# A change to a kernel

A Trainium2 kernel in Tile for eight cores. Each change is traced through the code before it is run; then its result is given, and at the end why.

## The inputs

From the reference program:

~~~python
kernel_name = 'mk_adaln_ffn_d1_seqx_r4_7fd389'
~~~

The reference program's inputs, by name, type and shape, before any split over the cores:

~~~text
x: bfloat16 [16, 256, 512]
cond_2048: bfloat16 [16, 512]
L0_cond_Wq: bfloat16 [256, 256]
L0_cond_Wk: bfloat16 [256, 256]
L0_cond_Wv: bfloat16 [256, 256]
L0_cond_b: bfloat16 [1]
L0_ffn_w_gate_up: bfloat16 [4096, 512]
L0_ffn_w_proj: bfloat16 [512, 2048]
~~~

## The kernel

This version passes the check below.

~~~python
import concourse.tile as tile
import concourse.bass as bass
from concourse import mybir
from concourse.masks import make_identity
BF = mybir.dt.bfloat16
F32 = mybir.dt.float32
I32 = mybir.dt.int32
U16 = mybir.dt.uint16
AF = mybir.ActivationFunctionType
ALU = mybir.AluOpType
AX = mybir.AxisListType
GROUP = [list(range(8))]
EPS = 1.1920928955078125e-07
SAFE = 300.0
def input_shard_spec():
    c = ("core_a", "core_b", "hbm")
    return {
        "x": (c, None, None),
        "cond_2048": (c, None),
        "L0_ffn_w_gate_up": (c, None),
        "L0_ffn_w_proj": (None, c),
    }
def kernel(tc, ins, outs):
    nc = tc.nc
    out = outs[0]
    x, cond = ins["x"], ins["cond_2048"]
    with tc.sbuf_pool(name="cs", bufs=1) as cs, \
         tc.sbuf_pool(name="wk", bufs=2) as wk, \
         tc.psum_pool(name="ps3", bufs=1) as ps3, \
         tc.psum_pool(name="ps1", bufs=2) as ps1, \
         tc.psum_pool(name="psV", bufs=1) as psV, \
         tc.psum_pool(name="psG", bufs=2) as psG, \
         tc.manual_schedule():
        wqkv = cs.tile([128, 3, 2, 256], BF, name="wqkv")
        xt = cs.tile([128, 4, 512], BF, name="xt")
        wg = cs.tile([128, 3072], BF, name="wg")
        mr = cs.tile([2, 512], BF, name="mr")
        xr = x[:, :, :].rearrange("b (k p) t -> p b k t", p=128)
        wsrc = ins["L0_ffn_w_gate_up"][:, :].rearrange("(a p) d -> p a d", p=128)
        wdst = wg[:, 0:2048].rearrange("p (a d) -> p a d", a=4)
        nc.scalar.dma_start(out=wqkv[:, 1, 0], in_=ins["L0_cond_Wk"][0:128, :])
        nc.scalar.dma_start(out=mr[:], in_=cond[:, :])
        nc.sync.dma_start(out=wqkv[:, 0, 0], in_=ins["L0_cond_Wq"][0:128, :])
        nc.sync.dma_start(out=xt[:, 0:2], in_=xr[:, 0])
        nc.sync.dma_start(out=wdst[:, 0:2], in_=wsrc[:, 0:2])
        for i, n in enumerate(("L0_cond_Wq", "L0_cond_Wk")):
            nc.sync.dma_start(out=wqkv[:, i, 1], in_=ins[n][128:256, :])
        nc.sync.dma_start(out=wqkv[:, 2], in_=ins["L0_cond_Wv"][:, :].rearrange("(a p) c -> p a c", p=128))
        nc.sync.dma_start(out=wdst[:, 2:4], in_=wsrc[:, 2:4])
        nc.sync.dma_start(out=xt[:, 2:4], in_=xr[:, 1])
        nc.sync.dma_start(out=wg[:, 2048:3072].rearrange("p (a d) -> p a d", a=4),
                          in_=ins["L0_ffn_w_proj"][:, :].rearrange("(a p) d -> p a d", p=128))
        warm = cs.tile([128, 512], BF, name="warm")
        nc.vector.memset(warm[:], 0.0)
        one = cs.tile([128, 1], F32, name="one")
        nc.vector.memset(one[:], 1.0)
        ones_bf = cs.tile([128, 1], BF, name="ones_bf")
        nc.vector.memset(ones_bf[:], 1.0)
        mhalf = cs.tile([128, 1], F32, name="mhalf")
        nc.vector.memset(mhalf[:], -0.5)
        tdum = cs.tile([128, 1], F32, name="tdum")
        nc.scalar.activation(tdum[:], one[:], AF.Exp)
        ident = cs.tile([128, 128], BF, name="ident")
        make_identity(nc, ident[:])
        pidx = cs.tile([128, 1], I32, name="pidx")
        nc.gpsimd.iota(pidx[:], pattern=[[0, 1]], base=0, channel_multiplier=1)
        jidx = cs.tile([128, 128], I32, name="jidx")
        nc.gpsimd.iota(jidx[:], pattern=[[1, 128]], base=0, channel_multiplier=0)
        ph = cs.tile([128, 1], I32, name="ph")
        nc.vector.tensor_scalar(ph[:], pidx[:], 4, None, op0=ALU.arith_shift_right)
        par = cs.tile([128, 1], I32, name="par")
        nc.vector.tensor_scalar(par[:], ph[:], 1, None, op0=ALU.bitwise_and)
        jh = cs.tile([128, 128], I32, name="jh")
        nc.vector.tensor_scalar(jh[:], jidx[:], 4, None, op0=ALU.arith_shift_right)
        phf = cs.tile([128, 1], F32, name="phf")
        nc.vector.tensor_copy(phf[:], ph[:])
        eo = cs.tile([128, 2], F32, name="eo")
        nc.vector.tensor_scalar(eo[:, 0:1], par[:], 0, None, op0=ALU.is_equal)
        nc.vector.tensor_scalar(eo[:, 1:2], par[:], 1, None, op0=ALU.is_equal)
        bdiag = cs.tile([128, 128], F32, name="bdiag")
        nc.vector.tensor_scalar(bdiag[:], jh[:], phf[:, 0:1], None, op0=ALU.is_equal)
        b64 = cs.tile([128, 128], BF, name="b64")
        nc.vector.memset(b64[:], 0.0)
        nc.vector.memset(b64[0:64, 0:64], 1.0)
        nc.vector.memset(b64[64:128, 64:128], 1.0)
        ones2 = cs.tile([2, 128], BF, name="ones2")
        nc.vector.memset(ones2[:], 1.0)
        ones_sq = cs.tile([128, 128], BF, name="ones_sq")
        nc.gpsimd.memset(ones_sq[:], 1.0)
        gall = cs.tile([128, 4], F32, name="gall")
        qmx = cs.tile([128, 4], F32, name="qmx")
        kmx = cs.tile([128, 4], F32, name="kmx")
        idf2 = cs.tile([2, 2], F32, name="idf2")
        nc.vector.tensor_copy(idf2[:], ident[0:2, 0:2])
        wps = ps3.tile([128, 3, 512], F32, name="wps", tag="t3")
        for _ in range(7):
            nc.tensor.matmul(wps[:, 0], warm[:, 0:128], warm[:], start=True, stop=True)
        def warm_pe(n, pool, tag):
            d = pool.tile([128, 512], F32, name="warmps", tag=tag)
            for _ in range(n):
                nc.tensor.matmul(d[:], warm[:, 0:128], warm[:], start=True, stop=True)
        wT = cs.tile([128, 3, 2, 256], BF, name="wT")
        def wtrans(parts, pool, tag, copy):
            tp = pool.tile([128, len(parts), 2, 128], BF, name="tp", tag=tag)
            for n, (i, ob) in enumerate(parts):
                for cb in range(2):
                    nc.tensor.transpose(tp[:, n, cb], wqkv[:, i, ob, cb * 128:(cb + 1) * 128], ident[:])
            (i, ob), (j, ob2) = parts[0], parts[-1]
            if i == j:
                dst = wT[:, i].rearrange("p c (o f) -> p o c f", o=2)[:, ob:ob2 + 1]
            else:
                dst = wT[:, i:j + 1, :, ob * 128:(ob + 1) * 128]
            if copy is nc.scalar:
                nc.scalar.copy(dst, tp[:])
            else:
                copy.tensor_copy(dst, tp[:])
        mcol = cs.tile([128, 10], F32, name="mcol")
        eff = cs.tile([2, 512], BF, name="eff")
        gd = cs.tile([2, 2], BF, name="gd")
        ge = cs.tile([128, 2, 2], F32, name="ge")
        def mask_a():
            a0 = cs.tile([2, 512], F32, name="a0")
            mm = cs.tile([2, 1], F32, name="mm")
            am = cs.tile([2, 1], F32, name="am")
            gv = cs.tile([2, 1], F32, name="gv")
            nc.vector.tensor_reduce(out=mm[:], in_=mr[:], op=ALU.max, axis=AX.X)
            nc.vector.tensor_scalar(am[:], mm[:], -1.0, 1.0, op0=ALU.mult, op1=ALU.add)
            nc.vector.tensor_scalar(gv[:], am[:], 0.0, None, op0=ALU.is_equal)
            nc.vector.tensor_scalar(gd[:], ident[0:2, 0:2], gv[:, 0:1], None, op0=ALU.mult)
            nc.vector.tensor_scalar(a0[:], mr[:], -1.0, 1.0, op0=ALU.mult, op1=ALU.add)
            nc.vector.tensor_scalar(eff[:], a0[:], am[:, 0:1], None, op0=ALU.is_equal)
        qs, ks, vs, yT = {}, {}, {}, {}
        BV = dict(pool=psV, tag="v")
        BG = dict(pool=psG, tag="g")
        qst = {}
        def qk_mm(c, i, pool=psG, tag="g"):
            b, ob = divmod(c, 2)
            osl = slice(ob * 128, ob * 128 + 128)
            qp = pool.tile([128, 512], F32, name="qk"[i] + "p", tag=tag)
            for cb in range(2):
                nc.tensor.matmul(qp[:], wT[:, i, cb, osl], xt[:, 2 * b + cb], start=cb == 0, stop=cb == 1)
            return qp
        def rmax(out, in_):
            nc.vector.tensor_reduce(out=out, in_=in_, op=ALU.max, axis=AX.X, apply_absolute_value=True)
        def gq(c):
            return mcol[:, 8 + c // 2:9 + c // 2]
        def q_part(c, bank):
            qp = qk_mm(c, 0, **bank)
            qs[c] = cs.tile([128, 512], BF, name=f"qt{c}")
            if c > 2:
                nc.scalar.copy(qs[c][:], qp[:])
            else:
                nc.vector.tensor_copy(qs[c][:], qp[:])
        kps, krs = {}, {}
        def k_mm(c, bank):
            kps[c] = qk_mm(c, 1, **bank)
        def k_evac(c):
            kp = kps[c]
            ke = cs.tile([128, 2, 512], BF, name=f"ke{c}")
            kr = cs.tile([128, 512], BF, name=f"kr{c}")
            if c > 2:
                nc.scalar.activation(kr[:], kp[:], AF.Copy, scale=gq(c))
            else:
                nc.vector.tensor_scalar(kr[:], kp[:], gq(c), None, op0=ALU.mult)
            for p in range(2):
                nc.gpsimd.tensor_scalar(ke[:, p], kr[:], eo[:, p:p + 1], None, op0=ALU.mult)
            ks[c], krs[c] = ke, kr
        def k_part(c, bank):
            k_mm(c, bank)
            k_evac(c)
        def q_max(c):
            rmax(qmx[:, c:c + 1], qs[c][:])
        def k_max(c):
            rmax(kmx[:, c:c + 1], krs[c][:] if c else ks[c][:].rearrange("p a t -> p (a t)"))
        def qkv_first():
            mps = psV.tile([128, 8], F32, name="mps", tag="v")
            qp = qk_mm(0, 0)
            gps = ps1.tile([128, 2], F32, name="gps", tag="t1")
            nc.tensor.matmul(gps[:], ones2[:], gd[:], start=True, stop=True)
            kp = qk_mm(0, 1)
            for kb in range(4):
                nc.tensor.matmul(mps[:, 2 * kb:2 * kb + 2], eff[:, kb * 128:(kb + 1) * 128], ident[0:2, 0:2],
                                 start=True, stop=True)
            qt = cs.tile([128, 512], BF, name="qt0")
            ke = cs.tile([128, 2, 512], BF, name="ke0")
            qs[0], ks[0] = qt, ke
            nc.scalar.copy(qt[:], qp[:])
            nc.vector.tensor_tensor(ge[:], eo[:].unsqueeze(1).broadcast_to([128, 2, 2]),
                                    gps[:].unsqueeze(2).broadcast_to([128, 2, 2]), op=ALU.mult)
            for p, lo, hi in ((0, 0, 128), (0, 128, 512), (1, 0, 512)):
                nc.vector.tensor_scalar(ke[:, p, lo:hi], kp[:, lo:hi], ge[:, 0, p:p + 1], None, op0=ALU.mult)
                if lo == 0 and p == 0:
                    nc.scalar.copy(mcol[:, 0:8], mps[:])
                    nc.scalar.copy(mcol[:, 8:10], gps[:])
        fl = cs.tile([128, 16], F32, name="fl")
        fl_all = cs.tile([128, 8, 16], F32, name="fl_all")
        unsafe = cs.tile([128, 1], I32, name="unsafe")
        okc = cs.tile([128, 1], BF, name="okc")
        qk = cs.tile([128, 4], F32, name="qk")
        def flag_qk():
            nc.vector.tensor_mul(qk[:], qmx[:], kmx[:])
        def flag_rows():
            bp = psV.tile([128, 4], F32, name="bp", tag="v")
            nc.tensor.matmul(bp[:], bdiag[:], qk[:], start=True, stop=True)
            nc.vector.tensor_scalar(gall[:], bp[:], SAFE, None, op0=ALU.is_le)
            oks = cs.tile([128, 1], F32, name="oks")
            nc.vector.tensor_reduce(out=oks[:], in_=gall[:], op=ALU.add, axis=AX.X)
            nc.vector.tensor_copy(okc[:], oks[:])
        def flag():
            n = psV.tile([128, 1], F32, name="nsafe", tag="v")
            nc.tensor.matmul(n[:], ones_sq[:], okc[:], start=True, stop=True)
            nc.vector.tensor_scalar(fl[:], n[:].broadcast_to([128, 16]), 511.5, None, op0=ALU.is_lt)
            with tc.collective(replica_groups=GROUP, shared_outs=[fl_all[:]], sems=1) as cc:
                inc = cc.remote_dma_broadcast_einops(fl_all[:], fl[:], remote_sem=cc.sems[0],
                                                     repeat="R p f -> S p R f")
                cc.wait_inc(cc.sems[0], inc, acquire=[fl_all[:]])
        def flag_any():
            nc.vector.tensor_reduce(out=unsafe[:], in_=fl_all[:, :, 0], op=ALU.max, axis=AX.X)
        def vproj(b, h, pool=psG, tag="g"):
            if h == 0:
                va = cs.tile([128, 4, 16, 17], BF, name=f"va{b}")
                vs[b] = va
                nc.gpsimd.tensor_copy(va[:, :, :, 16],
                                      mcol[:, b:8:2].unsqueeze(2).broadcast_to([128, 4, 16]))
            va = vs[b]
            vp = pool.tile([128, 2, 16, 16], F32, name="vp", tag=tag)
            for j in range(2):
                tb = 2 * h + j
                for cb in range(2):
                    nc.tensor.matmul(vp[:, j].rearrange("p a d -> p (a d)"),
                                     xt[:, 2 * b + cb, tb * 128:(tb + 1) * 128], wT[:, 2, cb],
                                     start=cb == 0, stop=cb == 1)
            nc.vector.tensor_tensor(va[:, 2 * h:2 * h + 2, :, 0:16], vp[:],
                                    mcol[:, 4 * h + b:4 * h + b + 3:2].unsqueeze(2).unsqueeze(3)
                                    .broadcast_to([128, 2, 16, 16]), op=ALU.mult)
        sc, pt = {}, {}
        def scores(k):
            c, pr, kb = k // 8, (k % 8) // 4, k % 4
            t3 = ps3.tile([128, 3, 512], F32, name="t3")
            t1 = ps1.tile([128, 512], F32, name="t1")
            for i in range(4):
                r = 32 * i
                nc.tensor.matmul(t3[:, i] if i < 3 else t1[:], ks[c][r:r + 32, pr, kb * 128:(kb + 1) * 128],
                                 qs[c][r:r + 32], start=True, stop=True)
            sc[k] = (t3, t1)
        def exp_a(k):
            p = wk.tile([128, 4, 512], BF, name="p", bufs=9)
            nc.scalar.activation(p[:, 0:3], sc[k][0][:], AF.Exp, scale=0.25)
            pt[k] = p
        def exp_b(k):
            nc.scalar.activation(pt[k][:, 3], sc[k][1][:], AF.Exp, scale=0.25)
        pvt = {}
        def pv_head(c, pr, i):
            b, ob = divmod(c, 2)
            if i == 0:
                pvt[c, pr] = psV.tile([128, 4, 4, 17], F32, name="pv", tag="v")
            pv = pvt[c, pr]
            k0 = 8 * c + 4 * pr
            for qb in range(4):
                for kb in range(4):
                    nc.tensor.matmul(pv[:, qb, i], pt[k0 + kb][:, i, qb * 128:(qb + 1) * 128],
                                     vs[b][:, kb, 8 * ob + 2 * i + pr], start=kb == 0, stop=kb == 3)
            if i == 3:
                if pr == 0:
                    yT[c] = cs.tile([128, 4, 2, 64], BF, name=f"y{c}")
                y = yT[c]
                rc = wk.tile([128, 4, 4], F32, name="rc")
                nc.vector.reciprocal(rc[:], pv[:, :, :, 16])
                nc.vector.tensor_tensor(y[:, :, pr].rearrange("p q (h d) -> p q h d", d=16),
                                        pv[:, :, :, 0:16], rc[:].unsqueeze(3).broadcast_to([128, 4, 4, 16]),
                                        op=ALU.mult)
        def exact_attention(c):
            b, ob = divmod(c, 2)
            kp = qk_mm(c, 1, **BV)
            mx = wk.tile([128, 4, 512], BF, name="mx", tag="p", bufs=9)
            kx, qh, px, pxt = (mx[:, n] for n in range(4))
            nc.vector.tensor_scalar(kx, kp[:], gq(c), None, op0=ALU.mult)
            bias = wk.tile([2, 512], BF, name="bias", bufs=1)
            nc.vector.tensor_scalar(bias[:], eff[:], -1.0, 1e30, op0=ALU.add, op1=ALU.mult)
            sel = wk.tile([2, 128], BF, name="sel", bufs=1)
            nc.vector.tensor_scalar(sel[:], ones2[:], idf2[:, b:b + 1], None, op0=ALU.mult)
            yf = yT[c][:].rearrange("p q e d -> p (q e d)")
            vf = vs[b][:].rearrange("p k h d -> p k (h d)")
            with tc.For_i(0, 32, 1) as it:
                h, qb = it // 4, it % 4
                nc.vector.tensor_scalar(qh, qs[c][:], bdiag[:, bass.ds(h * 16, 1)], None, op0=ALU.mult)
                sp = psV.tile([128, 512], F32, name="sx", tag="v")
                nc.tensor.matmul(sp[:], qh[:, bass.ds(qb * 128, 128)], kx, start=True, stop=False)
                nc.tensor.matmul(sp[:], sel[:], bias[:], start=False, stop=True)
                nm = wk.tile([128, 1], F32, name="nm", bufs=1)
                nc.vector.tensor_reduce(out=nm[:], in_=sp[:], op=ALU.max, axis=AX.X)
                nc.vector.tensor_scalar(nm[:], nm[:], -0.25, None, op0=ALU.mult)
                nc.scalar.activation(px, sp[:], AF.Exp, bias=nm[:, 0:1], scale=0.25)
                tp = psV.tile([128, 512], BF, name="pxt", tag="v")
                for kb in range(4):
                    nc.tensor.transpose(tp[:, kb * 128:(kb + 1) * 128], px[:, kb * 128:(kb + 1) * 128], ident[:])
                nc.vector.tensor_copy(pxt, tp[:])
                pv = psV.tile([128, 17], F32, name="pvx", tag="v")
                for kb in range(4):
                    nc.tensor.matmul(pv[:], pxt[:, kb * 128:(kb + 1) * 128],
                                     vf[:, kb, bass.ds(h * 17 + 136 * ob, 17)], start=kb == 0, stop=kb == 3)
                rc = wk.tile([128, 1], F32, name="rcx", bufs=1)
                nc.vector.reciprocal(rc[:], pv[:, 16:17])
                nc.vector.tensor_scalar(yf[:, bass.ds(qb * 128 + (h % 2) * 64 + (h // 2) * 16, 16)], pv[:, 0:16],
                                        rc[:, 0:1], None, op0=ALU.mult)
        def exact_ffn(c):
            yc = yT[c][:].rearrange("p q e (i d) -> p q i e d", d=16)
            with tc.For_i(0, 8, 1) as t:
                for n in range(2):
                    wf = WA[n][:].rearrange("p r f -> p (r f)")
                    gu = psV.tile([128, 2, 128], F32, name="gux", tag="v")
                    for i in range(2):
                        for kb in range(4):
                            o = (t // 2) * 1024 + (t % 2) * 128 + (4096 * i + 256 * kb)
                            nc.tensor.matmul(gu[:, i], wf[:, bass.ds(o, 128)], yc[:, kb], start=kb == 0, stop=kb == 3)
                    th = wk.tile([128, 256], BF, name="tanh", bufs=3)[:, 0:128]
                    nc.scalar.activation(th, gu[:, 0], AF.Tanh)
                    sl = wk.tile([128, 256], BF, name="sl", bufs=3)[:, 0:128]
                    nc.vector.scalar_tensor_tensor(sl, th, 1.0, gu[:, 0], op0=ALU.add, op1=ALU.mult)
                    hd = hT[c][:, bass.ds(8 * n + t, 1)].rearrange("p j f -> p (j f)")
                    h2 = h2T[c][:, bass.ds(8 * n + t, 1)].rearrange("p j f -> p (j f)")
                    nc.vector.tensor_tensor(hd, sl, gu[:, 1], op=ALU.mult)
                    nc.vector.tensor_tensor(h2, hd, hd, op=ALU.mult)
        WA = [cs.tile([128, 8, 1024], BF, name=f"WA{i}") for i in range(3)]
        wst = {}
        def w_load(i, evac, pool=psG, tag="g"):
            tp = pool.tile([128, 1024], BF, name="tpw", tag=tag)
            for j in range(8):
                if i < 2:
                    src = wg[:, (2 * i + j % 2) * 512 + (j // 2) * 128:][:, 0:128]
                else:
                    src = wg[:, 2048 + (j % 4) * 256 + (j // 4) * 128:][:, 0:128]
                nc.tensor.transpose(tp[:, j * 128:(j + 1) * 128], src, ident[:])
            raw = wk.tile([128, 1024], BF, name="wraw")
            ab = wk.tile([128, 1024], BF, name="wabs")
            wst[i] = [raw, ab]
            if evac == "act":
                nc.scalar.copy(raw[:], tp[:])
            else:
                nc.vector.tensor_copy(raw[:], tp[:])
                w_abs(i)
        def w_abs(i):
            raw, ab = wst[i]
            nc.vector.tensor_scalar(ab[:].bitcast(U16), raw[:].bitcast(U16), 0x7FFF, None, op0=ALU.bitwise_and)
        def w_scale(i, j, pool=psG, tag="g"):
            raw, ab = wst[i][0:2]
            if j == 0:
                wst[i].append(wk.tile([128, 1024], BF, name="whalf"))
            half = wst[i][2]
            sp = pool.tile([128, 512], F32, name="sp", tag=tag)
            nc.tensor.matmul(sp[:], b64[:], ab[:, j * 512:(j + 1) * 512], start=True, stop=True)
            nc.vector.tensor_scalar(half[:, j * 512:(j + 1) * 512], sp[:], 1.0 / 128.0, 0.5e-8,
                                    op0=ALU.mult, op1=ALU.max)
        def w_gt(i):
            raw, ab, half = wst[i]
            nc.vector.tensor_tensor(ab[:], ab[:], half[:], op=ALU.is_gt)
        def w_sign(i):
            raw, ab, half = wst[i]
            nc.vector.tensor_scalar(raw[:].bitcast(U16), raw[:].bitcast(U16), 0x8000, None, op0=ALU.bitwise_and)
            nc.vector.tensor_tensor(raw[:].bitcast(U16), raw[:].bitcast(U16), half[:].bitcast(U16),
                                    op=ALU.bitwise_or)
        def w_send(i, eng):
            raw, ab, half = wst[i]
            mine = cs.tile([128, 1024], BF, name=f"mine{i}")
            eng.tensor_tensor(mine[:], raw[:], ab[:], op=ALU.mult)
            with tc.collective(replica_groups=GROUP, shared_outs=[WA[i][:]], sems=1) as cc:
                inc = cc.remote_dma_broadcast_einops(WA[i][:], mine[:], remote_sem=cc.sems[0],
                                                     repeat="R p f -> S p R f")
                cc.wait_inc(cc.sems[0], inc, acquire=[WA[i][:]])
        hT, h2T, gut = {}, {}, {}
        HBS = ((0, 1, 4, 5), (8, 9, 12, 13), (2, 3, 6, 7), (10, 11, 14, 15))
        def gu_mm(hc, u, tail=False, bank=None):
            c, pr = divmod(hc, 2)
            if pr == 0 and u == 0 and c not in hT:
                hT[c] = wk.tile([128, 16, 128], BF, name="h")
                h2T[c] = wk.tile([128, 16, 128], BF, name="h2")
            if bank:
                gt = bank["pool"].tile([128, 512], F32, name="gux", tag=bank["tag"])
            elif tail and u % 2:
                gt = ps1.tile([128, 512], F32, name="gu1", tag="t1")
            else:
                gt = psG.tile([128, 512], F32, name="gu", tag="g")
            gu = gt[:].rearrange("p (a f) -> p a f", a=8)
            ysl = yT[c][:, :, pr]
            for i in range(8):
                hb = HBS[u][i % 4]
                r = hb // 4 + (4 if i >= 4 else 0)
                wv = WA[(hb % 4) // 2][:, r].rearrange("p (k f) -> p k f", k=4)
                for kb in range(4):
                    nc.tensor.matmul(gu[:, i], wv[:, kb, (hb % 2) * 128:(hb % 2) * 128 + 128], ysl[:, kb],
                                     start=kb == 0, stop=kb == 3)
            gut[hc, u] = gu
        def gu_act(hc, u, last=False):
            c, pr = divmod(hc, 2)
            gu = gut[hc, u]
            th = wk.tile([128, 256], BF, name="tanh", bufs=3)[:].rearrange("p (a f) -> p a f", a=4)
            nc.scalar.activation(th, gu[:, 0:4], AF.Tanh)
            sl = wk.tile([128, 256], BF, name="sl", bufs=3)[:].rearrange("p (a f) -> p a f", a=4)
            nc.vector.scalar_tensor_tensor(sl, th, 1.0, gu[:, 0:4], op0=ALU.add, op1=ALU.mult)
            hd = hT[c][:, 4 * u:4 * u + 4].rearrange("p j (i e d) -> p j i e d", e=2, d=16)[:, :, :, pr]
            h2d = h2T[c][:, 4 * u:4 * u + 4].rearrange("p j (i e d) -> p j i e d", e=2, d=16)[:, :, :, pr]
            nc.vector.tensor_tensor(hd, sl.rearrange("p j (i d) -> p j i d", d=16),
                                    gu[:, 4:8].rearrange("p j (i d) -> p j i d", d=16), op=ALU.mult)
            (nc.vector if last else nc.gpsimd).tensor_tensor(h2d, hd, hd, op=ALU.mult)
        ppt, invt, sst = {}, {}, {}
        def sumsq(c, lo=0, hi=16, tail=False):
            if lo == 0:
                sst[c] = (ps1 if tail else psV).tile([128, 1], F32, name="ss", tag="t1" if tail else "v")
            ss = sst[c]
            for hb in range(lo, hi):
                nc.tensor.matmul(ss[:], h2T[c][:, hb], ones_bf[:], start=hb == 0, stop=hb == 15)
            if hi == 16:
                v = wk.tile([128, 1], F32, name="v")
                nc.vector.tensor_scalar(v[:], ss[:], 0.25 / 2048.0, EPS / 16.0, op0=ALU.mult, op1=ALU.add)
                if c not in invt:
                    invt[c] = cs.tile([128, 1], F32, name=f"inv{c}")
                nc.gpsimd.tensor_tensor(invt[c][:], v[:], mhalf[:], op=ALU.pow)
        def proj(c, lo, hi, d0, d1, pool=None, tag="v"):
            if lo == 0:
                ppt[c, d0] = (pool or psV).tile([128, d1 - d0], F32, name="pp", tag=tag)[:]
            for j in range(lo, hi):
                hb = HBS[j // 4][j % 4]
                o = (hb % 2) * 512
                nc.tensor.matmul(ppt[c, d0], hT[c][:, j], WA[2][:, hb // 2, o + d0:o + d1],
                                 start=j == 0, stop=j == 15)
        ot, evt = {}, {}
        def scale_res(c, d0, d1):
            if c not in ot:
                ot[c] = cs.tile([128, 512], BF, name=f"o{c}")
            nc.vector.scalar_tensor_tensor(ot[c][:, d0:d1], ppt[c, d0], invt[c][:, 0:1], xt[:, c, d0:d1],
                                           op0=ALU.mult, op1=ALU.add)
        def projq(c, q):
            proj(c, 0, 16, q * 128, q * 128 + 128)
            scale_res(c, q * 128, q * 128 + 128)
        def store(c, d0, d1):
            b, ob = divmod(c, 2)
            dst = out[:, ob * 128:(ob + 1) * 128, d0:d1].rearrange("(r b) p t -> b p r t", b=2)
            nc.sync.dma_start(out=dst[b], in_=evt[c, d0][:])
        def bcast(cc, i, c, d0, d1):
            return cc.remote_dma_broadcast_einops(evt[c, d0][:], ot[c][:, d0:d1], remote_sem=cc.sems[i],
                                                  repeat="R p f -> S p R f")
        def new_every(c, d0=0, d1=512):
            if (c, d0) not in evt:
                evt[c, d0] = cs.tile([128, 8, d1 - d0], BF, name=f"every{c}_{d0}")
            return evt[c, d0][:]
        def send(c):
            with tc.collective(replica_groups=GROUP, shared_outs=[new_every(c)], sems=1) as cc:
                inc = bcast(cc, 0, c, 0, 512)
                cc.wait_inc(cc.sems[0], inc, acquire=[evt[c, 0][:]])
            store(c, 0, 512)
        mask_a()
        wtrans([(0, 0)], psG, "g", nc.scalar)
        wtrans([(1, 0)], psG, "g", nc.scalar)
        for _ in range(1):
            nc.tensor.matmul(wps[:, 1], warm[:, 0:128], warm[:], start=True, stop=True)
        qkv_first()
        scores(0)
        exp_a(0)
        w_load(0, "dve")
        wtrans([(2, 0), (2, 1)], psV, "v", nc.scalar)
        exp_b(0)
        fill = {k: [] for k in range(64)}
        post = {k: [] for k in range(64)}
        def at(k, fn, *a, **kw):
            fill[k].append((fn, a, kw))
        at(1, warm_pe, 2, **BV)
        at(2, warm_pe, 2, **BV)
        at(4, warm_pe, 2, **BG)
        at(0, w_scale, 0, 0)
        at(0, w_scale, 0, 1)
        at(0, vproj, 0, 0)
        at(0, vproj, 0, 1)
        at(0, w_gt, 0)
        at(0, w_sign, 0)
        at(0, w_send, 0, nc.vector)
        at(1, w_load, 1, "dve")
        at(2, wtrans, [(0, 1), (1, 1)], psV, "v", nc.vector)
        at(3, w_scale, 1, 0)
        at(3, w_scale, 1, 1)
        at(3, w_gt, 1)
        at(3, w_sign, 1)
        at(3, w_send, 1, nc.vector)
        at(4, q_part, 1, BG)
        at(4, k_mm, 1, BG)
        at(4, k_evac, 1)
        at(6, w_load, 2, "dve", **BV)
        at(7, w_scale, 2, 0, **BV)
        at(9, w_scale, 2, 1, **BV)
        at(9, w_gt, 2)
        at(10, q_part, 2, BV)
        at(10, w_sign, 2)
        at(10, w_send, 2, nc.gpsimd)
        at(11, k_part, 2, BV)
        at(13, vproj, 1, 0, **BV)
        at(15, vproj, 1, 1, **BV)
        at(14, q_part, 3, BV)
        at(19, k_part, 3, BV)
        at(22, flag_rows)
        at(23, flag)
        for c in range(2):
            at(8 * c + 17, sumsq, c)
        bg = {k: fill[k] for k in fill}
        fill = {k: [] for k in range(64)}
        for hc in range(8):
            c, pr = divmod(hc, 2)
            at(4 * hc + 4, pv_head, c, pr, 2)
            at(4 * hc + 4, pv_head, c, pr, 3)
        for k in range(40):
            fill[k].extend(bg[k])
        late = []
        for hc in range(8):
            for u in range(4):
                k = 4 * hc + 6 + u
                if k < 32:
                    at(k, gu_mm, hc, u)
                    post[k + 1].append((hc, u))
                else:
                    late.append((hc, u))
        for k, fn, c in ((9, q_max, 0), (10, q_max, 1), (12, k_max, 0), (13, k_max, 1), (14, q_max, 2), (15, k_max, 2),
                         (19, q_max, 3), (20, k_max, 3)):
            at(k, fn, c)
        at(20, flag_qk)
        for c in range(3):
            for q, k in enumerate((17, 18, 21, 22)):
                if c < 2:
                    at(8 * c + k, projq, c, q)
        def exact_all():
            with tc.If(nc.values_load(unsafe[0:1, 0:1], min_val=0, max_val=1) == 1):
                for d in (hT, h2T):
                    hx = wk.tile([128, 4, 512], BF, name="hx", tag="p", bufs=9)
                    for c in range(4):
                        d[c] = hx[:].rearrange("p a (b t) -> p (a b) t", b=4)
                for c in range(4):
                    exact_attention(c)
                    exact_ffn(c)
                    sumsq(c)
                    proj(c, 0, 16, 0, 512)
                    scale_res(c, 0, 512)
                    if c == 3:
                        evt[c, 0] = evt[0, 0]
                    send(c)
        at(23, send, 0)
        at(30, flag_any)
        at(31, send, 1)
        at(31, sumsq, 2)
        at(31, projq, 2, 0)
        for hc in range(8):
            c, pr = divmod(hc, 2)
            at(4 * hc + 3, pv_head, c, pr, 0)
            at(4 * hc + 3, pv_head, c, pr, 1)
        for k in range(32):
            if k:
                exp_a(k)
                for cu in post[k]:
                    gu_act(*cu)
                exp_b(k)
            if k < 31:
                scores(k + 1)
            for fn, a, kw in fill[k]:
                fn(*a, **kw)
        for cu in post[32]:
            gu_act(*cu)
        for fn, a, kw in fill[32]:
            fn(*a, **kw)
        parts = ((2, 0, 512), (3, 0, 256), (3, 256, 512))
        with tc.collective(replica_groups=GROUP, shared_outs=[new_every(*p) for p in parts], sems=3) as cc:
            for q in range(1, 4):
                pool, tag = ((psG, "g"), (ps1, "t1"), (psV, "v"))[q - 1]
                proj(2, 0, 16, q * 128, q * 128 + 128, pool, tag)
                scale_res(2, q * 128, q * 128 + 128)
            inc = bcast(cc, 0, *parts[0])
            cc.wait_inc(cc.sems[0], inc, acquire=[evt[2, 0][:]])
            store(*parts[0])
            prev = None
            for j, (hc, u) in enumerate(late):
                gu_mm(hc, u, tail=True)
                if prev:
                    gu_act(*prev)
                prev = (hc, u)
            gu_act(*prev, last=True)
            proj(3, 0, 12, 0, 256)
            sumsq(3, 0, 12, tail=True)
            sumsq(3, 12, 16, tail=True)
            proj(3, 12, 16, 0, 256)
            scale_res(3, 0, 256)
            inc = bcast(cc, 1, *parts[1])
            proj(3, 0, 16, 256, 512, pool=psG, tag="g")
            scale_res(3, 256, 512)
            inc2 = bcast(cc, 2, *parts[2])
            cc.wait_inc(cc.sems[1], inc, acquire=[evt[3, 0][:]])
            store(*parts[1])
            cc.wait_inc(cc.sems[2], inc2, acquire=[evt[3, 256][:]])
            store(*parts[2])
        exact_all()
~~~

## The check

Each version is built for the chip and then run in the instruction-level simulator with its race detector on. The run must end, and the outputs must be finite and agree with the reference within bounds. A version can fail by a data race, a semaphore race, a deadlock, NaN or inf, wrong values, a read of memory that it has not written, or a refusal by the build. The simulator fills memory that was never written with NaN and refuses most reads of bytes that still belong to an earlier tile. Tile gives a tile its slot at its first write; tiles of one tag take their slots in the order in which the code first writes them, while other ready work may be reordered; a deadlock over slots is found when the kernel is built.

## Change 1, to the kernel above

~~~diff
--- before.py
+++ after.py
@@ -498,7 +498,7 @@
         at(22, flag_rows)
         at(23, flag)
         for c in range(2):
-            at(8 * c + 17, sumsq, c)
+            at((17, 22)[c], sumsq, c)
         bg = {k: fill[k] for k in fill}
         fill = {k: [] for k in range(64)}
         for hc in range(8):
@@ -510,7 +510,7 @@
         late = []
         for hc in range(8):
             for u in range(4):
-                k = 4 * hc + 6 + u
+                k = 4 * hc + (6 if hc < 2 else 5) + u
                 if k < 32:
                     at(k, gu_mm, hc, u)
                     post[k + 1].append((hc, u))
@@ -521,9 +521,9 @@
             at(k, fn, c)
         at(20, flag_qk)
         for c in range(3):
-            for q, k in enumerate((17, 18, 21, 22)):
+            for q, k in enumerate((14, 17, 18, 21)):
                 if c < 2:
-                    at(8 * c + k, projq, c, q)
+                    at((17, 18, 21, 22)[q] if c == 0 else 8 + k, projq, c, q)
         def exact_all():
             with tc.If(nc.values_load(unsafe[0:1, 0:1], min_val=0, max_val=1) == 1):
                 for d in (hT, h2T):
@@ -541,9 +541,9 @@
                     send(c)
         at(23, send, 0)
         at(30, flag_any)
-        at(31, send, 1)
-        at(31, sumsq, 2)
-        at(31, projq, 2, 0)
+        at(30, send, 1)
+        at(30, sumsq, 2)
+        at(30, projq, 2, 0)
         for hc in range(8):
             c, pr = divmod(hc, 2)
             at(4 * hc + 3, pv_head, c, pr, 0)
~~~

### Trace

1. The diff, hunk by hunk.
 - Hunk 1: `sumsq(1)` moves from trip 25 to trip 22. It touches PSUM tag "v", `h2T[1]` and `invt[1]`. `sumsq(0)` stays at 17.
 - Hunk 2: for `hc >= 2`, `gu_mm` moves one trip earlier, and its `gu_act` through `post[k + 1]` moves with it. It touches PSUM tag "g", `tanh`, `sl`, and the tiles "h" and "h2" (tag bufs=2). It also decides which units go to `late`.
 - Hunk 3: `projq` for c=1 moves from 25, 26, 29, 30 to 22, 25, 26, 29. For c=0 it stays at 17, 18, 21, 22. It touches tag "v", `hT[c]` and `ot[c]`.
 - Hunk 4: `send(1)`, `sumsq(2)` and `projq(2, 0)` move from 31 to 30.

2. Hunk 1, data. The units of c=1 are hc=2 at 13..16 and hc=3 at 17..20, and the last `gu_act` is in `post[21]`. `sumsq(1)` at fill[22] therefore follows all sixteen columns of `h2T[1]`. `invt[1]` is first read by `projq(1,0)`, also at 22. The background list is put in fill[22] before the `projq` entries, so `fill[k].extend(bg[k])` settles that order.

3. Hunk 1, tag "v" (one slot). `pv` is held from the end of trip 4hc+3 to the start of trip 4hc+4: the last `at` loop appends heads 0 and 1, and heads 2 and 3 are entered first. No other "v" tile falls inside that window. In trip 22 the "v" order is `bp`, `ss` of c=1, `pp` of (0,384), `pp` of (1,0). Each is drained by VectorE before the next one needs the slot, in code order.

4. Hunk 2, inputs. For hc=2 the first unit is at 13, and `yT[1][:, :, 0]` is finished by `pv_head(1,0,3)` at 12. For hc=4, `y` is finished at 20 and u=0 is at 21. For hc=6, 28 precedes 29. Every `gu_mm` follows its `y` write.

5. Hunk 2, tag "g" (two slots). Trip 13 now has two units, (1,3) and (2,0). (1,2) was issued at 12 and is consumed at `post[13]`, ahead of fill[13]. Two live tiles fit two slots, and `post[14]` consumes both. A `tanh`/`sl` pair in each of the two `gu_act` calls fits bufs=3.

6. Hunk 2, the tail. hc=6 gives 29, 30, 31, and u=3 has k=32, so `late` is (6,3), (7,0)..(7,3). `post[32]` holds (6,2), which the code after the loop runs. All 32 units appear once. `late[0]` with u=3 takes "t1" of `ps1`, two slots, after `projq` q=2 used one and `scale_res` drained it. That closes.

7. Hunk 2, tag "h" (two slots), c=3. `hT[3]` takes the slot of `hT[1]`. `gu_mm(6,0)` is at 29, so the first write, `nc.vector.tensor_tensor(hd, ...)`, is in `post[30]`. The last reader of `hT[1]` is `projq(1,3)`, now at 29. The order is reader first, then write. `h2T[1]` has its last reader at 22, so it is also clear.

8. Tag "h", c=2. `hT[2]` takes the slot of `hT[0]`. `gu_mm(4,0)` is at 4*4+5+0 = 21, so `post[22]` runs `gu_act(4,0)`, whose `hd` operation is the first write of `hT[2]`. The last readers of `hT[0]` are `projq(0,0..3)` at fill 17, 18, 21 and 22. Within trip 22 the loop runs `for cu in post[k]` before `for fn, a, kw in fill[k]`. So the first write of `hT[2]` stands in the code before the matmuls of `projq(0,3)`:
 `nc.tensor.matmul(ppt[c, d0], hT[c][:, j], ...)`.
 Before the change the write was in `post[23]`, after fill[22]. The inversion is new. `h2` is not affected, since `sumsq(0)` ran at 17.

9. Could another slot serve? Tag "h" lives in `wk` with bufs=2, and `hT[1]` holds the other slot until `projq(1,3)` at 29. No free slot exists at `post[22]`. The slot can only come from `hT[0]`, which is released after all its accessors, `projq(0,3)` included.

10. Question: does the wait merely delay VectorE until TensorE gets to `projq(0,3)`? TensorE in fill[22] first issues `bp` in `flag_rows`, `ss` of `sumsq(1)` and `gu_mm(4,1)`, then `pp` for (0,384).
 - `bp` gets the "v" slot once `scale_res(0,256,384)` of trip 21 drains, which precedes `hd` on VectorE.
 - `ss` needs `bp` drained by `nc.vector.tensor_scalar(gall[:], bp[:], ...)`, a VectorE instruction that stands after `hd`.
 - `pp` of (0,384) needs `ss` drained by `nc.vector.tensor_scalar(v[:], ss[:], ...)`, also a VectorE instruction after `hd`.
 The Trainium skill's PSUM page states that the VectorE queue is strict FIFO. With `hd` emitted at its code position, `gall` cannot start until `hd` ends. The ring is: `hd` waits for release of `hT[0]`, that waits for the matmuls of `projq(0,3)`, those wait for tag "v", and that waits for `gall` and `v` behind `hd`.

11. Could a reordering open the ring? It would have to emit `gall` and `v` ahead of `hd` on VectorE; these do not depend on `hd`, so a scheduler free to reorder ready work could do it. The whole body sits under `tc.manual_schedule()`, which points to code order being kept on each engine. How far that mode reorders is not printed, so some doubt remains. Under code order the allocation has no free slot, and the cycle is found at build.

12. Hunk 3, rest. `projq(1,0)` at 22 needs all of `hT[1]`, last written in `post[21]`; that holds. Trips 25, 26 and 29 hold no live `pv`. `ot[1]` is complete at 29.

13. Hunk 4. `send(1)` at 30 reads `ot[1]` after 29. `sumsq(2)` at 30 reads `h2T[2]`: hc=5 is at 25..28, and the last `gu_act` is in `post[29]`. `projq(2,0)` follows `sumsq(2)` in the list. `evt[1,0]` is a fresh tile of its own. No fault here.

14. Weighing. The moves for c=1 and c=3 keep their orders. The one for c=2 does not: `projq(0,3)` stayed at 22, while the write that reuses its tile moved to `post[22]`. Memory would not be corrupted, since the slot wait protects it; the failure forecast is a deadlock over tag "h", seen at build. Only a reordering of the VectorE work in trip 22 would let it pass.

Verdict before the run: it deadlocks (chance of passing: 17 in 100).

### Result

The version deadlocked.

~~~text
concourse.bass_interp.DeadlockException: Deadlock detected!
Tile h_1654 (needed by I-1713, InstTensorTensor from kernel.py::402) is waiting for a slot of tag 'h' (without tag= or offset=, a tile's tag is its name) of pool 'wk' (bufs=2); all of that tag's slots are held by h_1042, h_494.
Tile ss_1728 (needed by I-1729, InstMatmult from kernel.py::411) is waiting for a slot of tag 'v' of pool 'psV' (bufs=1); all of that tag's slots are held by bp_1722.
If the tiles on a line above must be live at the same time, raise bufs= for their tag or give some of them another tag.
Core 0, ins I-1714, InstTensorTensor from kernel.py::404 deadlocked waiting for instruction I-1713, InstTensorTensor from kernel.py::402 to complete in instruction I-1714
Core 0, ins I-1724, InstTensorScalarPtr from kernel.py::205 deadlocked waiting for instruction I-1713, InstTensorTensor from kernel.py::402 to start in instruction I-1724
Core 0, ins I-1726, InstTensorReduce from kernel.py::207 deadlocked waiting for instruction I-1724, InstTensorScalarPtr from kernel.py::205 to complete in instruction I-1726
Core 0, ins I-1727, InstTensorCopy from kernel.py::208 deadlocked waiting for instruction I-1726, InstTensorReduce from kernel.py::207 to complete in instruction I-1727
Core 0, ins I-1730, InstMatmult from kernel.py::411 deadlocked waiting for instruction I-1729, InstMatmult from kernel.py::411 to start in instruction I-1730
Core 0, ins I-1731, InstMatmult from kernel.py::411 deadlocked waiting for instruction I-1730, InstMatmult from kernel.py::411 to start in instruction I-1731
Core 0, ins I-1735, InstMatmult from kernel.py::411 deadlocked waiting for 
~~~

## Trying a fix

Steps 8 to 10 found it: I-1713 at line 402 is the `hd` write of `gu_act(4, 0)` and needs the slot of `hT[0]`, likely h_494. I-1724 at line 205 is `gall`, stuck behind it; bp_1722 therefore keeps tag 'v' from ss_1728 and `projq(0, 3)`.

~~~diff
--- before.py
+++ after.py
@@ -524,5 +524,5 @@
             for q, k in enumerate((14, 17, 18, 21)):
                 if c < 2:
-                    at((17, 18, 21, 22)[q] if c == 0 else 8 + k, projq, c, q)
+                    at((17, 18, 20, 21)[q] if c == 0 else 8 + k, projq, c, q)
         def exact_all():
             with tc.If(nc.values_load(unsafe[0:1, 0:1], min_val=0, max_val=1) == 1):
~~~

All readers of `hT[0]` now stand at trip 21 or earlier, ahead of `post[22]`. In trip 20 the new `pp` follows `pv_head(2, 0, 3)`, whose VectorE reads free tag "v"; in trip 21 no `pv` is live. `invt[0]` exists since trip 17, and `send(0)` stays at 23. No tile is added. The remaining risk is a fault in the tail or in the earlier `send(1)` that the deadlock hid; the recount shows none. Chance of passing: 88 in 100.

The patched version passed the check.

The run confirms that the build finds no deadlock and that the check passes; the patched version was not run on a chip. The patch cures the fault and keeps the four hunks apart from two trip numbers for c=0. With the write left in `post[22]`, what mattered was that `projq(0,3)` stand ahead of it, which trip 21 gives. `projq(0,2)` at 20 also moved, though it already stood before `post[22]`, so its need is not proven. No other printed place needs mending.

## Why change 1 failed

The deciding rule is Tile's: a tile takes its slot at its first write, and a slot is free only after the last use of its old tile. The Trainium skill's PSUM page says that VectorE's queue is strict FIFO, and the message shows that code order was kept here: `gall` waited for `hd`. The printed message is cut off before the matmuls of `projq(0,3)`; their place behind `ss` on TensorE is read from the code. Before the change the write stood in `post[23]`, after `projq(0,3)` in fill[22], and that order alone kept the ring open.

On a chip. The build stops while the instructions are being ordered, so no program exists and nothing reaches a chip.

The trace in hindsight. The forecast of a deadlock was right. Step 8 decided it by comparing the write in `post[22]` with the reader in fill[22], and steps 9 and 10 closed the ring.

Step 3 is false for trip 22: "Each is drained by VectorE before the next one needs the slot". `bp` is never drained there, because its drain stands behind `hd`; step 10 overturns this without saying so.

Step 11 left open whether VectorE work might be reordered around `hd`. The result settles it: the `gall` instruction waited for `hd` to start. The patched version passed with the trip-22 write left where the change put it, which bears out step 14's naming of `projq(0,3)` as the reader that had stayed behind.

To carry over. When a move advances the first write of a tile whose tag has no free slot, check whether the last use of the slot's old tile still stands earlier in the code. If it does not, check whether that use waits, directly or through other instructions and slots, for anything queued behind the write on the write's engine. If it does, no other slot of the tag can come free, and that engine keeps code order, as under `tc.manual_schedule()` here, the ring is closed.
